# A change to a kernel

A Trainium2 kernel in raw Bass. Each change is traced through the code before it is run; then its result is given, and at the end why.

## The inputs

From the reference program:

~~~python
kernel_name = 'mk_adj_preln_d4_adj_r2_0abb9e'
~~~

The reference program's inputs, by name, type and shape:

~~~text
x: float32 [2048, 128]
adj: float32 [2048, 2048]
L0_gnn_W: float32 [128, 128]
L0_gnn_b: float32 [128]
L1_gnn_W1: float32 [64, 128]
L1_gnn_W2: float32 [64, 64]
L1_gnn_W3: float32 [64, 128]
L1_gnn_U1: float32 [2, 128, 128]
L1_gnn_U2: float32 [2, 128, 128]
L1_gnn_ln_g: float32 [128]
L1_gnn_ln_b: float32 [128]
L2_gnn_W: float32 [128, 128]
L3_gnn_weight: float32 [128, 128]
L3_gnn_bias: float32 [128]
~~~

## The kernel

This version passes the check below. Parts that the changes do not touch are left out, as marked.

~~~python
from contextlib import ExitStack, contextmanager
import numpy as np
import concourse.bass as bass
from concourse import mybir
ALU = mybir.AluOpType
ACT = mybir.ActivationFunctionType
AX = mybir.AxisListType
F32 = mybir.dt.float32
I32 = mybir.dt.int32
U8 = mybir.dt.uint8
P = 128
N = 2048
NT = N // P
DA = 64
BK = 512
G = BK // P
NB = NT // G
STEPS = 2
TOP_P = 0.9
LN_EPS = 1e-5
# ... lines 21 to 30 left out
UNIT = 2 * P
UNITS = N // UNIT
# ... lines 33 to 45 left out
W1T, W3T, W2T, U1T, U2T, L2WT, L3WT = 0, 1, 2, 3, 5, 7, 8
B0, LNG, LNB, B3 = 0, 1, 2, 3
class Steps:
    def __init__(self, eng, sem):
        self.eng, self.sem, self.base, self.n = eng, sem, 0, 0
    def put(self, ins):
        ins.then_inc(self.sem, 1)
        self.n += 1
    def wait(self, back=0):
        self.eng.wait_ge(self.sem, self.base + self.n - back)
# ... lines 56 to 58 left out
    def settle(self):
        self.eng.sem_inc(self.sem, 1)
        self.n += 1
    @contextmanager
    def loop(self, i, trips, each):
        at = self.base + self.n
        self.base, self.n = at + i * each, 0
        yield
        assert self.n == each, (self.n, each)
        self.base, self.n = at + trips * each, 0
def over(ap, shape):
    return ap.unsqueeze(2).to_broadcast(shape)
def gnn_kernel(nc, x, adj, W0, b0, W1, W2, W3, U1, U2, ln_g, ln_b, L2W, L3W, b3, out):
    x_rows = x.rearrange("(t p) c -> p t c", p=P)
    out_rows = out.rearrange("(t p) c -> p t c", p=P)
    adj_tiles = adj.rearrange("(t p) j -> p t j", p=P)
    keep_x1 = nc.dram_tensor("keep_x1", [N, P], F32).ap().rearrange("(t p) c -> p t c", p=P)
# ... lines 76 to 79 left out
    with ExitStack() as ctx:
        def sb(name, shape, dt=F32):
            return ctx.enter_context(nc.sbuf_tensor(name, shape, dt))
        def sem(name):
            return ctx.enter_context(nc.semaphore(name))
        AT = sb("AT", [P, UNITS, NT, UNIT])
        row = AT[:, :, :, :].rearrange("p u j c -> p (u j c)").rearrange("p (r n) -> p r n", n=N)
        EA = sb("EA", [P, G, N])
        EB = row[:, 0:G, :]
        K = sb("K", [P, NT, P])
        hr = sb("hr", [P, NT, P])
        R = sb("R", [P, NT, P])
        XT = sb("XT", [P, N])
        XR = XT[:, :].rearrange("p (t c) -> p t c", c=P)
        keys = K[0:DA, :, :].rearrange("p t c -> p (t c)")
        ST = [sb(f"ST{i}", [P, BK]) for i in range(2)]
        T = sb("T", [P, G, P])
        WT = sb("WT", [P, 9, P])
        BC = sb("BC", [P, 4, P])
        ident = sb("ident", [P, P])
# ... lines 100 to 116 left out
        xaT = row[:, 7, :]
# ... lines 118 to 125 left out
        nd = sb("nd", [P, NT])
        cs = sb("cs", [P, NT])
        es = sb("es", [P, NT])
        esc = sb("esc", [P, NT])
        Dn = sb("Dn", [P, NT])
# ... lines 131 to 133 left out
        sm = sb("sm", [P, 6, G])
        negmax = sb("negmax", [P, 2, G])
        mxv = sb("mxv", [P, 2])
        Z = sb("Z", [P, 2, G])
        ksum4 = sb("ksum4", [P, 4])
# ... lines 139 to 142 left out
        soft, num, den, pa, pb, ahead, seen8, after, f_old = [se[:, m, :] for m in range(9)]
# ... lines 144 to 165 left out
        h3_rows = [T, U[:, 3 * G:4 * G, :]]
        kept_pos = [U[:, G * (q + 1):G * (q + 2), :] for q in range(2)]
        hy = EA[:, 1, 2 * BK:2 * BK + 12 * NT].rearrange("p (m t) -> p m t", t=NT)
        sqj = EA[:, 3, 0:BK].rearrange("p (k c) -> p k c", c=P)
        hm = EA[:, 1, 2 * BK + 12 * NT:2 * BK + 13 * NT].bitcast(I32)
        PS = ctx.enter_context(nc.psum_tensor("PS", [P, 8, BK], F32))
        def bank(b):
            return PS[:, b, :]
        def halves(b):
# ... lines 175 to 191 stand in the diff
         af_out, out_ok, bc_dma, root_ok, z_summed, h3_sq, mx_sq, sure_steps,
         ksum_ok, mean_mm, mean_ok, lnz_ok, gap_ok, guess_steps, guess_ok,
         cs_ok, at_saved, un_half, un_st, un_t, un_row, un_pr, un_z, th_ok, sum_ok, roots_ok, fin_sq, bias_ok, h2_t, h2_st, hw_mm, x2_ok) = [sem(n) for n in names.split()]
# ... lines 195 to 200 stand in the diff
                    "act": (h_st, s_out, ps_st, mx_sb), "dve": (ps_row,)}
        def start_at_one(eng, name):
            for s in one_from[name]:
                eng.sem_inc(s, 1)
# ... lines 205 to 208 left out
        def natural(t):
            s = t % (2 * G)
            return EA[:, s, :] if s < G else EB[:, s - G, :]
# ... lines 212 to 217 stand in the diff
            return 2 * ((2 * G - 1) * (gi - gi // NB - 1) + G * m)
        block = ctx.enter_context(nc.Block())
        raw = hr
        small = [(W0s, W0), (BC[:, B0, :], b0.unsqueeze(0).to_broadcast([P, P])), (raw[0:DA, 0, :], W1),
                 (raw[0:DA, 1, :], W3), (raw[0:DA, 2, 0:DA], W2), (raw[:, 3, :], U1[0]), (raw[:, 4, :], U1[1]),
                 (raw[:, 5, :], U2[0]), (raw[:, 6, :], U2[1]), (raw[:, 7, :], L2W), (raw[:, 8, :], L3W)]
        def blk_tiles(i):
            return bass.ds(i * G, G)
        @block.sync
        def _(sp):
            for s in range(G):
# ... lines 229 to 239 stand in the diff
            sp.wait_ge(at_t, 4 * NT)
            sp.dma_start(EA[:, 3, :], deg_dram.rearrange("t p -> (t p)").unsqueeze(0).to_broadcast([P, N]))\
              .then_inc(deg_d2, 16)
# ... lines 243 to 251 stand in the diff
            for u in range(2 * UNITS + 1):
                if u < 2 * UNITS:
                    c = COLUMNS[u]
# ... lines 255 to 259 left out
                if 0 < u <= UNITS:
# ... lines 261 to 263 left out
                    sp.dma_start(keep_z[:, 2 * c:2 * c + 2, :], T[:, 2 * q:2 * q + 2, :]).then_inc(z_dma, 16)
            sp.wait_ge(z_dma, UNITS * 16)
            def back(u):
                sp.dma_start(AT[:, u, :, :], keep_at[:, u, :, :]).then_inc(at_back[u // 2], 16)
# ... lines 268 to 274 stand in the diff
            for t in range(G):
                if t == G - 1:
                    sp.wait_ge(z_summed, 1)
                natural_load(t)
            sp.wait_ge(sum_ok, sums_by(2 * NB - 1, 1) + 2 * (G - 1))
            for n, src in ((1, ln_g), (2, ln_b), (3, b3)):
                sp.dma_start(BC[:, n, :], src.unsqueeze(0).to_broadcast([P, P])).then_inc(bc_dma, 16)
# ... lines 282 to 361 left out
        def _(pe):
            def turn(dst, src):
                p = src.shape[0]
                return pe.transpose(dst, src, ident[0:p, 0:p])
            start_at_one(pe, "pe")
            pe.wait_ge(ident_ok, 1)
            with pe.Fori(0, NB) as i:
                for s in range(G):
                    t = i * G + s
                    pe.wait_ge(nat_in[s], 16 * (i + 1))
                    for b in range(4):
                        pe.wait_ge(at_out, 4 * t + b + 1)
                        for k in range(4):
                            j = 4 * b + k
                            tr = turn(bank(4 + b)[:, k * P:(k + 1) * P], EA[:, s, j * P:(j + 1) * P])
                        tr.then_inc(at_t, 1)
                    if s == 2:
                        pe.wait_ge(h_ready, i + 1)
                        pe.wait_ge(h_st, 1 + i)
                        for k in range(4):
                            tr = turn(bank(0)[:, k * P:(k + 1) * P], T[:, k, :])
                        tr.then_inc(h_t, 1)
                    if s == 3:
                        pe.wait_ge(h_st, 1 + i + 1)
                        pe.wait_ge(s_out, 1 + i)
                        pe.wait_ge(in_small, 16 * len(small))
                        for k in range(4):
                            mm = pe.matmul(bank(1)[:, k * P:(k + 1) * P], ST[0][:, k * P:(k + 1) * P], W0s,
                                           start=True, stop=True)
                        mm.then_inc(s_mm, 1)
            pe.wait_ge(at_out, 4 * NT + 4)
            turn(bank(4)[:, 0:DA], raw[0:DA, 0, :])
            turn(bank(4)[:, P:P + DA], raw[0:DA, 1, :])
            turn(bank(4)[0:DA, 2 * P:2 * P + DA], raw[0:DA, 2, 0:DA])
            turn(bank(4)[:, 3 * P:4 * P], raw[:, 3, :])
            for k in range(4):
                turn(bank(5)[:, k * P:(k + 1) * P], raw[:, 4 + k, :])
# ... lines 399 to 427 stand in the diff
                    pe.wait_ge(un_row, UNITS)
                if u > 0:
                    pe.wait_ge(un_st, u)
                    pe.wait_ge(un_row, min(u, UNITS))
                left = hr if p == 0 else Xf
                for j in range(NT):
                    if j % HALF == 0:
                        pe.wait_ge(slab_in[j // HALF], 16 * (u + 1))
                    mm = pe.matmul(bank(6)[:, 2 * P:4 * P], left[:, j, :], slab[:, j, :],
                                   start=(j == 0), stop=(j == NT - 1))
                    if j == HALF - 1:
                        mm.then_inc(un_half, 1)
# ... lines 440 to 443 left out
                mm.then_inc(un_half, 1)
            def unit_rows(u):
# ... lines 446 to 448 left out
                if p == 0:
                    for k in range(2):
                        tr = turn(bank(6)[:, (2 + k) * P:(3 + k) * P], st[:, k * P:(k + 1) * P])
                    tr.then_inc(un_t, 1)
                if u > 0:
                    pe.wait_ge(un_z, u)
                for k in range(2):
                    mm = pe.matmul(bank(7)[:, (2 + k) * P:(3 + k) * P], st[:, k * P:(k + 1) * P], WT[:, U1T + p, :],
# ... lines 457 to 465 stand in the diff
                    pe.wait_ge(s_out, 1 + NB)
                    pe.wait_ge(deg_s, 1)
# ... lines 468 to 473 stand in the diff
                src = XT if step == 0 else xaT
                gi = NB * step + g
                if gi - 1 in BOTH:
                    pe.wait_ge(exp_ok, G * gi)
                if gi > 0:
                    pe.wait_ge(q_out, gi)
                if gi > 2:
                    pe.wait_ge(z_ok, G * (gi if g == 0 else gi - 2))
                issued = units_by(NB * step + (1 if g == 3 else 0))
                if g == 2:
                    issued += min(G, UNITS_IN[NB * step])
                if issued > 0:
                    pe.wait_ge(un_z, issued)
                pe.matmul(bank(7)[0:DA, :], WT[:, W1T, 0:DA], src[:, g * BK:(g + 1) * BK], start=True, stop=True)\
                  .then_inc(t1_mm, 1)
                pe.wait_ge(t1_out, gi + 1)
                pe.matmul(bank(7)[0:DA, :], WT[0:DA, W2T, 0:DA], ST[0][0:DA, :], start=True, stop=True)\
                  .then_inc(q_mm, 1)
            def means(step, g):
                gi = NB * step + g
                pe.wait_ge(q_out, gi + 1)
                pe.wait_ge(ksum_ok, step + 1)
                if gi > 0:
                    pe.wait_ge(mean_ok, gi)
                for k in range(G):
# ... lines 499 to 504 stand in the diff
                if gi in BOTH:
                    used = G * gi + k - 1 if k > 1 else G * gi
                else:
                    used = G * gi + k
                if used > 0:
                    pe.wait_ge(exp_ok, used)
                if gi in BOTH and k == 1:
                    pe.wait_ge(mean_ok, gi + 1)
                for n in range(4):
                    mm = pe.matmul(bank(half(gi, k) + n), ST[1][0:DA, k * P:(k + 1) * P],
                                   keys[:, n * BK:(n + 1) * BK],
                                   start=True, stop=True)
                mm.then_inc(logits_ok, 1)
# ... lines 518 to 523 left out
            def result_turned(step, g, k):
# ... lines 525 to 530 left out
                src = xa_rows[:, G * g + k, :] if step == 0 else T[:, k, :]
                turn(bank(7)[:, 0:P], src).then_inc(ex_turned, 1)
            def projected(step, g, k):
                pe.wait_ge(exT_ok, G * (NB * step + g) + k + 1)
                aT = xaT[:, (G * g + k) * P:(G * g + k + 1) * P] if step == 0 else xa2T[:, k * P:(k + 1) * P]
                mm = pe.matmul(bank(7)[:, P:2 * P], aT, WT[:, U2T + step, :], start=True, stop=(step == 0))
# ... lines 537 to 539 left out
            def attend(step, g, k, between=None):
# ... lines 541 to 548 left out
                def turns(b):
# ... lines 550 to 554 left out
                    for n in range(4):
                        j = 4 * b + n
                        tr = turn(bank(4 + b % 2)[:, n * P:(n + 1) * P], cands[k][:, j * P:(j + 1) * P])
                    tr.then_inc(e_turned, 1)
                def mults(b):
# ... lines 560 to 563 left out
                    for n in range(4):
                        j = 4 * b + n
                        mm = pe.matmul(bank(6)[:, 0:P], stg[b % 2][:, n * P:(n + 1) * P], left[:, j, :],
# ... lines 567 to 581 left out
                mults(3)
                if k == G - 1:
# ... lines 584 to 603 stand in the diff
                for g in range(NB):
                    more = g < NB - 1
                    if g > 0 and more:
                        logits(step, g + 1, 1)
                    for k in range(G):
                        if g > 0:
                            attend(step, g - 1, k, (lambda: logits(step, g + 1, k + 1)) if more and 0 < k < G - 1 else None)
                        else:
                            if k > 0:
                                logits(step, 1, k)
# ... lines 614 to 625 left out
            def multiplied(t):
                here, count = natural_in(t)
                pe.wait_ge(here, count)
                pe.wait_ge(h2_ok, t // G + 1)
                for n in range(4):
                    mm = pe.matmul(bank(n), hr[:, t, :], natural(t)[:, n * BK:(n + 1) * BK],
# ... lines 632 to 655 left out
            def own_part(b):
                for k in range(4):
                    mm = pe.matmul(bank(b)[:, k * P:(k + 1) * P], XT[:, (b * G + k) * P:(b * G + k + 1) * P],
                                   WT[:, L2WT, :], start=True, stop=True)
                mm.then_inc(hw_mm, 1)
            def combined(i, part):
                q = i % 2
                if part == 0:
                    pe.wait_ge(ps_st, 1 + NB + i + 1)
                    pe.wait_ge(ps_row, 1 + NB + i)
                    for k in range(4):
                        tr = turn(bank(6)[:, k * P:(k + 1) * P], ST[q][:, k * P:(k + 1) * P])
                    tr.then_inc(ps_t, 1)
                elif part == 1:
                    pe.wait_ge(h3_ok, i + 1)
                    pe.wait_ge(x2_ok, NB)
                    for k in range(4):
                        tr = turn(bank(1)[:, k * P:(k + 1) * P], h3_rows[q][:, k, :])
                    tr.then_inc(h3_t, 1)
                else:
                    pe.wait_ge(h3_st, 1 + i)
                    pe.wait_ge(mx_sb, 1 + i)
                    for k in range(4):
                        mm = pe.matmul(bank(2)[:, k * P:(k + 1) * P], hs[:, k * P:(k + 1) * P], WT[:, L3WT, :],
                                       start=True, stop=True)
                    mm.then_inc(mx_mm, 1)
            PARTS = {1: 0, 11: 1, 14: 2}
            for i in range(NB):
                b = ORDER[i]
                pe.wait_ge(ps_st, 1 + NB + i - 1)
# ... lines 686 to 692 stand in the diff
                        own_part(ORDER[j // G])
                    if i > 0 and j in PARTS:
                        combined(i - 1, PARTS[j])
                mm.then_inc(ps_mm, 1)
            for part in range(3):
                combined(NB - 1, part)
            def last_rows(b):
                q = b % 2
                pe.wait_ge(ps_st, 1 + 2 * NB + b + 1)
                if b > 1:
                    pe.wait_ge(ps_row, 1 + 2 * NB + b - 1)
                    pe.wait_ge(fin_sq, G * (b - 1))
                for k in range(4):
                    tr = turn(bank(6 + q)[:, k * P:(k + 1) * P], ST[q][:, k * P:(k + 1) * P])
                tr.then_inc(ps_t, 1)
            for b in range(NB):
# ... lines 709 to 715 stand in the diff
                        last_rows(b - 1)
                mm.then_inc(ps_mm, 1)
            last_rows(NB - 1)
        @block.scalar
        def _(act):
            def settle():
                act.sem_inc(act_steps, 1)
            def copy(dst, src):
                return act.activation(dst, src, ACT.Copy)
            start_at_one(act, "act")
            act.preload_act_table_set("natural_log_exp_and_others")
# ... lines 727 to 735 stand in the diff
                        copy(AT[:, bass.ds(2 * i + s // 2, 1), 4 * b:4 * b + 4, s % 2 * P:s % 2 * P + P]
                             .rearrange("p u j c -> p (u j) c"), rows(4 + b)).then_inc(at_out, 1)
                    if s == 2:
                        act.wait_ge(h_t, 1 + i + 1)
                        act.wait_ge(s_mm, 1 + i)
                        copy(ST[0][:, :], bank(0)).then_inc(h_st, 1)
                    if s == 3:
                        act.wait_ge(s_mm, 1 + i + 1)
                        settle()
                        copy(R[:, blk_tiles(i), :], rows(1)).then_inc(s_out, 1)
            act.wait_ge(wt_t, 1)
            copy(WT[:, 0, 0:DA], bank(4)[:, 0:DA]).then_inc(wt_ok, 1)
            copy(WT[:, 1, 0:DA], bank(4)[:, P:P + DA]).then_inc(wt_ok, 1)
            copy(WT[0:DA, 2, 0:DA], bank(4)[0:DA, 2 * P:2 * P + DA]).then_inc(wt_ok, 1)
            copy(WT[:, 3, :], bank(4)[:, 3 * P:4 * P]).then_inc(wt_ok, 1)
            copy(WT[:, 4:8, :], rows(5)).then_inc(wt_ok, 1)
# ... lines 752 to 778 stand in the diff
                copy(ST[0][0:DA, :], bank(7)[0:DA, :]).then_inc(t1_out, 1)
                act.wait_ge(q_mm, gi + 1)
                copy(ST[1][0:DA, :], bank(7)[0:DA, :]).then_inc(q_out, 1)
            def unit_sums(u):
# ... lines 783 to 785 left out
                copy(unit_st[u % 2], bank(6)[:, 2 * P:4 * P]).then_inc(un_st, 1)
# ... lines 787 to 831 left out
            def sums_below(step, g, m, tiles):
# ... lines 833 to 838 left out
                for k in tiles:
                    for f, func in enumerate((ACT.Relu, ACT.Sign)):
                        if n > 1:
                            act.wait_ge(sum_ok, n - 1)
                        act.activation(act_junk[f], E[:, k, :], func, scale=-1.0, bias=th[:, k:k + 1],
                                       accum_out=below[:, f, k:k + 1]).then_inc(sum_ok, 1)
                        n += 1
            def attend(step, g, k, between=None):
                gi = NB * step + g
                def result_out(k):
                    c = G * gi + k
                    act.wait_ge(ex_turned, c + 1)
                    dst = xaT[:, (G * g + k) * P:(G * g + k + 1) * P] if step == 0 else xa2T[:, k * P:(k + 1) * P]
# ... lines 852 to 855 left out
                for b in range(4):
# ... lines 857 to 860 left out
                    copy(stg[b % 2], bank(4 + b % 2)).then_inc(e_copied, 1)
# ... lines 862 to 866 left out
                if step == 1 and g == 0 and k == 0:
                    act.wait_ge(z_dma, UNITS * 16)
                dst = xa_rows[:, G * g + k, :] if step == 0 else T[:, k, :]
                act.activation(dst, bank(6)[:, 0:P], ACT.Copy, scale=rS[:, g % 2, k:k + 1]).then_inc(ex_ok, 1)
# ... lines 871 to 883 stand in the diff
                queries(step, 1)
                u = sum(UNITS_IN[:NB * step])
                for g in range(NB):
                    last = sum(UNITS_IN[:NB * step + g + 1])
                    more = g < NB - 1
                    def unit_next():
                        nonlocal u
# ... lines 891 to 959 left out
            for b in range(NB):
# ... lines 961 to 967 left out
                for k in range(G):
                    act.activation(sqj[:, k, :], rows(6 + q)[:, k, :], ACT.Square,
                                   accum_out=sm[:, 0, k:k + 1]).then_inc(fin_sq, 1)
# ... lines 971 to 973 left out
        def _(dve):
            v = Steps(dve, dve_steps)
            GP = [P, G, P]
            def tt(o, x0, x1, op):
                return dve.tensor_tensor(o, x0, x1, op)
            def ts(o, x0, s1, op1, s2=None, op2=None):
                return dve.tensor_scalar(o, x0, s1, s2, op1, op2) if op2 is not None else \
                    dve.tensor_scalar(o, x0, s1, None, op1)
            def stt(o, x0, s, op0, x1, op1, **k):
# ... lines 983 to 1026 stand in the diff
            v(dve.reciprocal(ri[:, :], rs[:, :]))
# ... lines 1028 to 1069 stand in the diff
            more = [dve.alloc_register(f"more{i}") for i in range(4)]
            dve.reg_mov(rounds, 0)
            t_, lo, hi = new[:, 0, :], br[:, 0, :], br[:, 7, :]
            f_hi, weights = br[:, 5, :], br[:, 3:5, :]
            def twice(ap):
                return ap.unsqueeze(1).to_broadcast([P, 2, G])
# ... lines 1076 to 1082 left out
            def row_max(gi, k, odd=0):
                par, b = gi % 2, half(gi, odd)
                dve.wait_ge(logits_ok, G * gi + k + 1)
# ... lines 1086 to 1094 stand in the diff
                ts(mean, PS[:, 6, MEANS + G * par:MEANS + G * par + G], 1.0 / N, ALU.mult).then_inc(mean_ok, 1)
            def guess_gap(gi):
                par = gi % 2
                dve.wait_ge(mean_ok, gi + 1)
# ... lines 1099 to 1101 left out
                v(tt(gap, lnz, mean, ALU.subtract))
                v(ts(gap, gap, 1e-6, ALU.max, 30.0, ALU.min))
                tt(top_ln, gap, lnz, ALU.add).then_inc(gap_ok, 1)
            def guess_first(gi):
                q = guess_of[gi % 2]
                dve.wait_ge(exp_ok, G * gi + G)
# ... lines 1108 to 1141 left out
                def put(self, ins):
                    ins.then_inc(self.sem, 1)
                    self.n += 1
                def wait(self, back=0):
                    dve.wait_ge(self.sem, self.at + (self.n - back))
# ... lines 1147 to 1149 left out
                def settle(self):
                    dve.sem_inc(self.sem, 1)
                    self.n += 1
# ... lines 1153 to 1682 left out
~~~

## The check

Each version is built for the chip and then run in the instruction-level simulator with its race detector on. The run must end, and the outputs must be finite and agree with the reference within bounds. A version can fail by a data race, a semaphore race, a deadlock, NaN or inf, wrong values, a read of memory that it has not written, or a refusal by the build. The simulator fills memory that was never written with NaN and refuses most reads of bytes that still belong to an earlier tile. The race detector takes semaphore waits and drains, with what follows from them, as order. Queue order serves between TensorE's matmuls and transposes, except in the row-tile case below; on another engine it does not order a compute instruction's write after an earlier compute instruction's read, whatever the distance. It also counts as data races, when nothing orders them, two engines on one PSUM bank and 32-partition quadrant, reads included; two matmuls from different row tiles of one tiling mode into one bank and quadrant; and two Pool instructions in which different Q7 cores both read or both write the same 16 partitions, the cores being counted from each operand's start partition. A wait on an engine's compute instruction covers its earlier compute instructions. Most reads of SBUF or PSUM bytes last written under another tensor's name are refused, padding included.

## Change 1, to the kernel above

~~~diff
--- before.py
+++ after.py
@@ -175,17 +175,17 @@
             return PS[:, b, :].rearrange("p (a c) -> p a c", c=UNIT)
         def rows(b):
             return PS[:, b, :].rearrange("p (k c) -> p k c", c=P)
-        names = """in_x in_small ident_ok expo_ok wt_t wt_ok nat_sum at_t at_out pw_in pw_out h_ready h_t h_st
+        names = """in_x in_small ident_ok expo_ok wt_t wt_ok nat_sum nat_act at_t at_out pw_in pw_out h_ready h_t h_st
             s_mm s_out nd_ok deg_t deg_s deg_d1 deg_d2 y_ok ps_mm ps_st ps_t ps_u ps_row ps_z z_dma
-            sums x1_dma late_in dve_steps act_steps pool_steps k_mm k_out t1_mm t1_out q_mm q_out
+            sums x1_ok late_in dve_steps act_steps pool_steps k_mm k_out t1_mm t1_out q_mm q_out
             logits_ok negmax_ok exp_ok round_steps kept_ok e_turned e_copied ex_mm ex_ok
             ex_turned exT_ok z_mm z_ok m_mm h2_ok m_st m_t xc_ok xc_t xc_st xc_mm h3_ok h3_t h3_st
             mx_mm mx_sb af_in af_out out_ok bc_dma root_ok z_summed h3_sq mx_sq
             sure_steps ksum_ok mean_mm mean_ok lnz_ok gap_ok guess_steps guess_ok
             cs_ok at_saved un_half un_st un_t un_row un_pr un_z th_ok sum_ok roots_ok fin_sq bias_ok h2_t h2_st hw_mm x2_ok"""
-        (in_x, in_small, ident_ok, expo_ok, wt_t, wt_ok, nat_sum, at_t, at_out, pw_in, pw_out,
+        (in_x, in_small, ident_ok, expo_ok, wt_t, wt_ok, nat_sum, nat_act, at_t, at_out, pw_in, pw_out,
          h_ready, h_t, h_st, s_mm, s_out, nd_ok, deg_t, deg_s, deg_d1, deg_d2, y_ok, ps_mm, ps_st,
-         ps_t, ps_u, ps_row, ps_z, z_dma, sums, x1_dma, late_in, dve_steps, act_steps, pool_steps,
+         ps_t, ps_u, ps_row, ps_z, z_dma, sums, x1_ok, late_in, dve_steps, act_steps, pool_steps,
          k_mm, k_out, t1_mm, t1_out, q_mm, q_out, logits_ok, negmax_ok, exp_ok, round_steps,
          kept_ok, e_turned, e_copied, ex_mm, ex_ok, ex_turned, exT_ok, z_mm, z_ok,
          m_mm, h2_ok, m_st, m_t, xc_ok, xc_t, xc_st, xc_mm, h3_ok, h3_t, h3_st, mx_mm, mx_sb, af_in,
@@ -195,6 +195,7 @@
         slab_in = [sem(f"slab_in{i}") for i in range(2)]
         nat_in = [sem(f"nat_in{i}") for i in range(G)]
         nat_eb = [sem(f"nat_eb{i}") for i in range(G)]
+        x1_dma = [sem(f"x1_dma{i}") for i in range(NB)]
         at_back = [sem(f"at_back{i}") for i in range(NB)]
         out_done = [sem(f"out_done{i}") for i in range(2)]
         one_from = {"pe": (s_mm, h_t, ps_t, xc_mm, mx_mm, h3_t),
@@ -212,6 +213,11 @@
         def natural_in(t):
             s = t % (2 * G)
             return (nat_in[s], 16 * (NB + 1 + t // (2 * G))) if s < G else (nat_eb[s - G], 16 * (1 + t // (2 * G)))
+        def summed_by_act(t):
+            return t % (2 * G) == 2 * G - 1
+        def row_sum_done(t):
+            by_act = sum(summed_by_act(s) for s in range(t + 1))
+            return (nat_act, by_act) if summed_by_act(t) else (nat_sum, t + 1 - by_act)
         def half(gi, k):
             return 4 * (k % 2) if gi in BOTH else 0
         def sums_by(gi, m=0):
@@ -229,11 +235,11 @@
                 sp.dma_start(EA[:, s, :], adj_tiles[:, s, :]).then_inc(nat_in[s], 16)
                 if s == 0:
                     sp.dma_start(K[:, :, :], x_rows).then_inc(in_x, 16)
-            with sp.Fori(1, NB) as i:
-                for s in range(G):
-                    sp.wait_ge(at_t, (i * G + s - G + 1) * 4)
-                    sp.wait_ge(nat_sum, i * G + s - G + 1)
-                    sp.dma_start(EA[:, s, :], adj_tiles[:, bass.ds(i * G + s, 1), :]).then_inc(nat_in[s], 16)
+            for t in range(G, NT):
+                done, count = row_sum_done(t - G)
+                sp.wait_ge(at_t, 4 * (t - G + 1))
+                sp.wait_ge(done, count)
+                sp.dma_start(EA[:, t % G, :], adj_tiles[:, t, :]).then_inc(nat_in[t % G], 16)
             sp.wait_ge(deg_s, 1)
             sp.dma_start(deg_dram, ST[1][0:NT, 0:P]).then_inc(deg_d1, 16)
             sp.wait_ge(deg_d1, 16)
@@ -243,9 +249,9 @@
             sp.wait_ge(at_out, 4 * NT + 4)
             with sp.Fori(0, UNITS) as u:
                 sp.dma_start(keep_at[:, bass.ds(u, 1), :, :], AT[:, bass.ds(u, 1), :, :]).then_inc(at_saved, 16)
-            with sp.Fori(0, NB) as i:
-                sp.wait_ge(h_ready, NB + i + 1)
-                sp.dma_start(keep_x1[:, blk_tiles(i), :], K[:, blk_tiles(i), :]).then_inc(x1_dma, 16)
+            for b in range(NB):
+                sp.wait_ge(x1_ok, b + 1)
+                sp.dma_start(keep_x1[:, b * G:(b + 1) * G, :], K[:, b * G:(b + 1) * G, :]).then_inc(x1_dma[b], 16)
             sp.wait_ge(at_saved, 16 * UNITS)
             sp.wait_ge(cs_ok, 1)
             sp.wait_ge(ps_mm, NB)
@@ -268,7 +274,8 @@
             def natural_load(t):
                 sp.dma_start(natural(t), adj_tiles[:, t, :]).then_inc(natural_in(t)[0], 16)
             sp.wait_ge(exp_ok, 2 * NT)
-            sp.wait_ge(x1_dma, 16 * NB)
+            for b in range(NB):
+                sp.wait_ge(x1_dma[b], 16)
             sp.dma_start(K[:, :, :], keep_x1).then_inc(late_in, 16)
             sp.wait_ge(kept_ok, 2 * NB - 1)
             sp.dma_start(z1r, keep_z).then_inc(late_in, 16)
@@ -399,29 +406,14 @@
             turn(bank(6)[:, 0:P], raw[:, 8, :]).then_inc(wt_t, 1)
             pe.wait_ge(nd_ok, 1)
             turn(bank(2)[0:NT, 0:P], nd[:, :]).then_inc(deg_t, 1)
-            def passes(p, left, unit_diagonal):
-                def rows_out(b, q):
-                    pe.wait_ge(ps_st, 1 + NB * p + b + 1)
-                    pe.wait_ge(ps_row, 1 + NB * p + b)
-                    for k in range(4):
-                        tr = turn(bank(6)[:, k * P:(k + 1) * P], ST[q][:, k * P:(k + 1) * P])
-                    tr.then_inc(ps_t, 1)
-                for i in range(NB // 2):
-                    for q in range(2):
-                        b = 2 * i + q
-                        pe.wait_ge(ps_st, 1 + NB * p + 2 * i)
-                        for j in range(NT):
-                            mm = pe.matmul(halves(4 + q), left[:, j, :], AT[:, 2 * b:2 * b + 2, j, :],
-                                           start=(j == 0), stop=(j == NT - 1))
-                            if unit_diagonal and j == 0:
-                                for k in range(4):
-                                    pe.matmul(bank(4 + q)[:, k * P:(k + 1) * P],
-                                              left[:, 4 * b + k, :],
-                                              ident[:, :], start=False, stop=False)
-                            if q == 1 and j == 3:
-                                rows_out(2 * i, 0)
-                        mm.then_inc(ps_mm, 1)
-                    rows_out(2 * i + 1, 1)
+            def first_rows(b):
+                q = b % 2
+                pe.wait_ge(ps_st, 1 + b + 1)
+                if b > 0:
+                    pe.wait_ge(ps_row, 1 + b)
+                for k in range(4):
+                    tr = turn(bank(6)[:, k * P:(k + 1) * P], ST[q][:, k * P:(k + 1) * P])
+                tr.then_inc(ps_t, 1)
             def unit_sums(u):
                 p, c = u // UNITS, COLUMNS[u]
                 if u == UNITS:
@@ -457,9 +449,7 @@
                                    start=True, stop=True)
                 mm.then_inc(un_pr, 1)
             pe.wait_ge(wt_ok, 6)
-            pe.wait_ge(y_ok, 1)
-            passes(0, R, True)
-            for b in range(NB):
+            def hr_turned(b):
                 pe.wait_ge(h_ready, NB + b + 1)
                 if b == 0:
                     pe.wait_ge(h_st, 1 + NB)
@@ -468,6 +458,35 @@
                 for k in range(4):
                     tr = turn(bank(b)[:, k * P:(k + 1) * P], hr[:, 4 * b + k, :])
                 tr.then_inc(h_t, 1)
+            def keys_of(n):
+                pe.wait_ge(h_st, 1 + NB + n + 1)
+                pe.matmul(bank(n)[0:DA, :], WT[:, W3T, 0:DA], XT[:, n * BK:(n + 1) * BK],
+                          start=True, stop=True).then_inc(k_mm, 1)
+            def first_query():
+                pe.matmul(bank(7)[0:DA, :], WT[:, W1T, 0:DA], XT[:, 0:BK], start=True, stop=True).then_inc(t1_mm, 1)
+            def second_query():
+                pe.wait_ge(t1_out, 1)
+                pe.matmul(bank(7)[0:DA, :], WT[0:DA, W2T, 0:DA], ST[0][0:DA, :], start=True, stop=True)\
+                  .then_inc(q_mm, 1)
+            MEANWHILE = {3: lambda: first_rows(2), 4: lambda: hr_turned(0), 5: lambda: hr_turned(1),
+                         7: lambda: keys_of(0), 8: lambda: keys_of(1), 9: first_query}
+            for b in range(NB):
+                if b > 1:
+                    pe.wait_ge(ps_st, 1 + b - 1)
+                for j in range(NT):
+                    if b == 0 and j % G == 0:
+                        pe.wait_ge(y_ok, j // G + 1)
+                    mm = pe.matmul(halves(4 + b % 2), R[:, j, :], AT[:, 2 * b:2 * b + 2, j, :],
+                                   start=(j == 0), stop=(j == NT - 1))
+                    if 0 < b < NB - 1 and j == 3:
+                        first_rows(b - 1)
+                    if b == NB - 1 and j in MEANWHILE:
+                        MEANWHILE[j]()
+                mm.then_inc(ps_mm, 1)
+            hr_turned(2)
+            first_rows(NB - 1)
+            second_query()
+            keys_of(2)
             def units_by(gi):
                 return sum(UNITS_IN[:gi])
             def queries(step, g):
@@ -499,6 +518,9 @@
                     mm = pe.matmul(bank(6)[:, MEANS + G * (gi % 2) + k:MEANS + G * (gi % 2) + k + 1],
                                    ST[1][0:DA, k * P:(k + 1) * P], ksum[0:DA, :], start=True, stop=True)
                 mm.then_inc(mean_mm, 1)
+            def logit_part(k, n):
+                return pe.matmul(bank(4 * k + n), ST[1][0:DA, k * P:(k + 1) * P], keys[:, n * BK:(n + 1) * BK],
+                                 start=True, stop=True)
             def logits(step, g, k):
                 gi = NB * step + g
                 pe.wait_ge(q_out, gi + 1)
@@ -584,20 +606,34 @@
                     result_turned(step, g, k)
                     projected(step, g, k)
             for step in range(STEPS):
-                src = XT if step == 0 else xaT
-                for n in range(4):
-                    if step == 0:
-                        pe.wait_ge(h_st, 1 + NB + n + 1)
-                    elif n == 0:
-                        pe.wait_ge(exp_ok, NT)
-                        pe.wait_ge(exT_ok, NT)
-                    pe.matmul(bank(n)[0:DA, :], WT[:, W3T, 0:DA], src[:, n * BK:(n + 1) * BK],
-                              start=True, stop=True).then_inc(k_mm, 1)
-                queries(step, 0)
-                means(step, 0)
-                pe.wait_ge(k_out, 4 * (step + 1))
-                for k in range(G):
-                    logits(step, 0, k)
+                if step == 0:
+                    pe.wait_ge(q_out, 1)
+                    for n in range(3):
+                        pe.wait_ge(k_out, n + 1)
+                        logit_part(0, n)
+                        if n < 2:
+                            logit_part(1, n)
+                    hr_turned(3)
+                    keys_of(3)
+                    pe.wait_ge(k_out, 4)
+                    logit_part(0, 3).then_inc(logits_ok, 1)
+                    logit_part(1, 3)
+                    means(0, 0)
+                    pe.wait_ge(mean_ok, 1)
+                    logit_part(1, 2).then_inc(logits_ok, 1)
+                    for k in range(2, G):
+                        logits(0, 0, k)
+                else:
+                    pe.wait_ge(exp_ok, NT)
+                    pe.wait_ge(exT_ok, NT)
+                    for n in range(4):
+                        pe.matmul(bank(n)[0:DA, :], WT[:, W3T, 0:DA], xaT[:, n * BK:(n + 1) * BK],
+                                  start=True, stop=True).then_inc(k_mm, 1)
+                    queries(step, 0)
+                    means(step, 0)
+                    pe.wait_ge(k_out, 4 * (step + 1))
+                    for k in range(G):
+                        logits(step, 0, k)
                 queries(step, 1)
                 means(step, 1)
                 logits(step, 1, 0)
@@ -686,7 +722,7 @@
                 pe.wait_ge(at_back[b], 16 if b == 1 else 32)
                 for j in range(NT):
                     if i == 0 and j % G == 0:
-                        pe.wait_ge(y_ok, 2 + j // G)
+                        pe.wait_ge(y_ok, NB + 1 + j // G)
                     mm = pe.matmul(halves(4 + i % 2), R[:, j, :], AT[:, 2 * b:2 * b + 2, j, :],
                                    start=(j == 0), stop=(j == NT - 1))
                     if i == 0 and j % G == G - 1:
@@ -709,7 +745,7 @@
                 pe.wait_ge(ps_st, 1 + 2 * NB + b - 1)
                 for j in range(NT):
                     if j % G == 0:
-                        pe.wait_ge(y_ok, 2 + NB + j // G)
+                        pe.wait_ge(y_ok, 2 * NB + 1 + j // G)
                     mm = pe.matmul(halves(4 + b % 2), XR[:, j, :], AT[:, 2 * b:2 * b + 2, j, :],
                                    start=(j == 0), stop=(j == NT - 1))
                     if b > 0 and j == 3:
@@ -727,9 +763,16 @@
             for dst, src in small:
                 act.dma_start(dst, src).then_inc(in_small, 16)
             act.sem_inc(at_out, 4)
-            with act.Fori(0, NB) as i:
+            row_junk = ST[1][:, :].bitcast(U8)
+            for i in range(NB):
                 for s in range(G):
                     t = i * G + s
+                    if summed_by_act(t):
+                        done, count = row_sum_done(t)
+                        act.wait_ge(nat_in[s], 16 * (i + 1))
+                        if count > 1:
+                            act.wait_ge(done, count - 1)
+                        act.activation(row_junk, EA[:, s, :], ACT.Copy, accum_out=nd[:, t:t + 1]).then_inc(done, 1)
                     for b in range(4):
                         act.wait_ge(at_t, 4 * t + b + 1)
                         settle()
@@ -752,27 +795,45 @@
             copy(WT[:, 8, :], bank(6)[:, 0:P]).then_inc(wt_ok, 1)
             act.wait_ge(deg_t, 1)
             copy(ST[1][0:NT, 0:P], bank(2)[0:NT, 0:P]).then_inc(deg_s, 1)
-            def block_out(p, i, q, waits):
-                b = 2 * i + q
-                act.wait_ge(ps_mm, NB * p + b + 1)
-                for s, v in waits:
-                    act.wait_ge(s, 1 + v + 2 * i)
-                copy(ST[q][:, :], bank(4 + q)).then_inc(ps_st, 1)
-            act.wait_ge(deg_d1, 16)
-            with act.Fori(0, NB // 2) as i:
-                for n in range(8):
-                    j = 8 * i + n
-                    col = AT[:, :, bass.ds(j, 1), :].rearrange("p u j c -> p u (j c)")
-                    act.activation(EA[:, n % 2, :].rearrange("p (u c) -> p u c", c=UNIT), col, ACT.Copy, accum_out=cs[:, bass.ds(j, 1)])\
-                       .then_inc(sums, 1)
-                    if n % 2 == 1:
-                        act.wait_ge(sums, 8 * i + n + 1)
-                        settle()
-                for q in range(2):
-                    block_out(0, i, q, [(ps_t, 0)])
-            for b in range(NB):
+            def column_sums(j0, j1):
+                for j in range(j0, j1):
+                    if j > 1:
+                        act.wait_ge(sums, j - 1)
+                    act.activation(EA[:, j % 2, :].rearrange("p (u c) -> p u c", c=UNIT), AT[:, :, j, :], ACT.Copy,
+                                   accum_out=cs[:, j:j + 1]).then_inc(sums, 1)
+            def first_out(b):
+                act.wait_ge(ps_mm, b + 1)
+                act.wait_ge(ps_t, 1 + b - 1)
+                copy(ST[b % 2][:, :], bank(4 + b % 2)).then_inc(ps_st, 1)
+            def hr_turned(b):
                 act.wait_ge(h_t, 1 + NB + b + 1)
                 copy(XT[:, b * BK:(b + 1) * BK], bank(b)).then_inc(h_st, 1)
+            def keys_of(step, n):
+                act.wait_ge(k_mm, 4 * step + n + 1)
+                act.activation(keys[:, n * BK:(n + 1) * BK], bank(n)[0:DA, :], ACT.Copy,
+                               accum_out=ksum4[0:DA, n:n + 1]).then_inc(k_out, 1)
+            act.wait_ge(deg_d1, 16)
+            SUMS_BY = (0, 6, 11, 16)
+            for b in range(NB - 1):
+                column_sums(SUMS_BY[b], SUMS_BY[b + 1])
+                first_out(b)
+            hr_turned(0)
+            hr_turned(1)
+            for n in range(2):
+                act.wait_ge(x1_dma[n], 16)
+                keys_of(0, n)
+            act.wait_ge(t1_mm, 1)
+            copy(ST[0][0:DA, :], bank(7)[0:DA, :]).then_inc(t1_out, 1)
+            first_out(NB - 1)
+            hr_turned(2)
+            act.wait_ge(q_mm, 1)
+            copy(ST[1][0:DA, :], bank(7)[0:DA, :]).then_inc(q_out, 1)
+            for n in range(2, NB):
+                if n == 3:
+                    hr_turned(3)
+                act.wait_ge(x1_dma[n], 16)
+                keys_of(0, n)
+            act.wait_ge(sums, NT)
             def queries(step, g):
                 gi = NB * step + g
                 act.wait_ge(t1_mm, gi + 1)
@@ -871,13 +932,10 @@
                 if k == G - 1:
                     result_out(k)
             for step in range(STEPS):
-                if step == 0:
-                    act.wait_ge(x1_dma, 16 * NB)
-                for n in range(4):
-                    act.wait_ge(k_mm, 4 * step + n + 1)
-                    act.activation(keys[:, n * BK:(n + 1) * BK], bank(n)[0:DA, :], ACT.Copy,
-                                   accum_out=ksum4[0:DA, n:n + 1]).then_inc(k_out, 1)
-                queries(step, 0)
+                if step == 1:
+                    for n in range(4):
+                        keys_of(1, n)
+                    queries(step, 0)
                 for k in range(G):
                     exponential(step, 0, k)
                 guess(step, 0)
@@ -983,44 +1041,42 @@
                 return dve.scalar_tensor_tensor(out=o, in0=x0, scalar=s, in1=x1, op0=op0, op1=op1, **k)
             def total(o, x0, op=ALU.add):
                 return dve.tensor_reduce(o, x0, AX.X, op)
-            def centred(dst, src):
-                v.settle()
-                v(total(sm[:, 0, :], src))
-                v(ts(sm[:, 1, :], sm[:, 0, :], 1.0 / P, ALU.mult))
-                v(tt(dst, src, over(sm[:, 1, :], GP), ALU.subtract))
-            def variance(c, sq, q=0):
-                v(tt(sq, c, c, ALU.mult))
-                v(total(sm[:, 0, :], sq))
-                ts(sm[:, 2 + 2 * q, :], sm[:, 0, :], 1.0 / P, ALU.mult, LN_EPS, ALU.add).then_inc(pw_in, 1)
-            def scaled(c, count, q=0):
+            def squares(c, sq):
+                for k in range(G):
+                    v.put(stt(sq[:, k, :], c[:, k, :], 1.0, ALU.mult, c[:, k, :], ALU.mult,
+                              accum_out=sm[:, 0, k:k + 1]))
+                v.wait()
+                ts(sm[:, 2, :], sm[:, 0, :], 1.0 / P, ALU.mult, LN_EPS, ALU.add).then_inc(pw_in, 1)
+            def scaled(dst, c, count):
                 dve.wait_ge(pw_out, count)
-                v(tt(c, c, over(sm[:, 3 + 2 * q, :], GP), ALU.mult))
-            def normed(src, sq, count):
-                centred(T[:, :, :], src)
-                variance(T[:, :, :], sq)
-                scaled(T[:, :, :], count)
+                for k in range(G):
+                    v.put(ts(dst[:, k, :], c[:, k, :], sm[:, 3, k:k + 1], ALU.mult, 0.0, ALU.max))
+                v.wait()
+                dve.sem_inc(h_ready, 1)
             start_at_one(dve, "dve")
             v.put(dve.memset(ones[:, :], 1.0))
             v(dve.memset(fl[:, :], 0))
             dve.wait_ge(in_x, 16)
             dve.wait_ge(expo_ok, 2)
             sq_early = XT[:, BK:2 * BK].rearrange("p (k c) -> p k c", c=P)
-            with dve.Fori(0, NB) as i, v.loop(i, NB, 12):
+            for i in range(NB):
                 for s in range(G):
                     t = i * G + s
-                    dve.wait_ge(nat_in[s], 16 * (i + 1))
-                    v.settle()
-                    total(nd[:, bass.ds(t, 1)], EA[:, s, :]).then_inc(nat_sum, 1)
+                    if not summed_by_act(t):
+                        dve.wait_ge(nat_in[s], 16 * (i + 1))
+                        total(nd[:, t:t + 1], EA[:, s, :]).then_inc(nat_sum, 1)
                     if s == 0:
                         dve.wait_ge(h_t, 1 + i)
-                        centred(T[:, :, :], K[:, blk_tiles(i), :])
+                        xb = K[:, i * G:(i + 1) * G, :]
+                        v(total(sm[:, 0, :], xb))
+                        v(ts(sm[:, 1, :], sm[:, 0, :], 1.0 / P, ALU.mult))
+                        v(tt(T[:, :, :], xb, over(sm[:, 1, :], GP), ALU.subtract))
                     if s == 1:
-                        variance(T[:, :, :], sq_early)
+                        squares(T, sq_early)
                     if s == 2:
-                        scaled(T[:, :, :], i + 1)
-                        v(ts(T[:, :, :], T[:, :, :], 0.0, ALU.max))
-                        dve.sem_inc(h_ready, 1)
-            dve.wait_ge(nat_sum, NT)
+                        scaled(T, T, i + 1)
+            for done, count in (row_sum_done(NT - 2), row_sum_done(NT - 1)):
+                dve.wait_ge(done, count)
             dve.sem_inc(nd_ok, 1)
             v(ts(rs[:, :], nd[:, :], 1.0, ALU.add))
             dve.sem_inc(pw_in, 2)
@@ -1028,42 +1084,54 @@
             n = NB + 2
             dve.wait_ge(pw_out, n - 1)
             dve.wait_ge(s_out, 1 + NB)
-            tt(R[:, :, :], R[:, :, :], over(Dn[:, :], [P, NT, P]), ALU.mult).then_inc(y_ok, 1)
+            for b in range(NB):
+                Rb = R[:, b * G:(b + 1) * G, :]
+                tt(Rb, Rb, over(Dn[:, b * G:(b + 1) * G], GP), ALU.mult).then_inc(y_ok, 1)
+            dve.wait_ge(s_mm, 1 + NB)
+            dve.wait_ge(y_ok, NB)
+            v(tt(XR, R[:, :, :], over(Dn[:, :], [P, NT, P]), ALU.mult))
+            v(tt(XR, XR, BC[:, B0, :].unsqueeze(1).to_broadcast([P, NT, P]), ALU.add))
+            dve.wait_ge(wt_ok, 6)
+            v(tt(WT[:, L2WT, :], WT[:, L2WT, :], ident[:, :], ALU.add))
+            v(ts(WT[:, L2WT, :], WT[:, L2WT, :], 0.45, ALU.mult))
             dve.wait_ge(deg_d2, 16)
             dve.wait_ge(at_out, 4 * NT + 4)
-            dve.wait_ge(s_mm, 1 + NB)
             sq_mid = EA[:, 2, 0:BK].rearrange("p (k c) -> p k c", c=P)
             junk0 = EA[:, 2, BK:2 * BK].bitcast(U8).rearrange("p (u c) -> p u c", c=UNIT)
             degrees = EA[:, 3, :].rearrange("p (u c) -> p u c", c=UNIT)
-            def edges(j):
-                col = AT[:, :, bass.ds(j, 1), :].rearrange("p u j c -> p u (j c)")
-                v(stt(junk0, col, 1.0, ALU.mult, degrees, ALU.mult, accum_out=es[:, bass.ds(j, 1)]))
-            EARLY = 4
-            with dve.Fori(0, EARLY) as j, v.loop(j, EARLY, 1):
-                edges(j)
-            with dve.Fori(0, NB) as i, v.loop(i, NB, 12):
-                edges(EARLY + i)
-                dve.wait_ge(ps_t, 1 + i + 1)
-                dve.wait_ge(h_t, 1 + NB)
-                v(tt(T[:, :, :], rows(6), over(Dn[:, blk_tiles(i)], GP), ALU.mult))
+            last_junk = T[:, :, :].rearrange("p k c -> p (k c)").bitcast(U8).rearrange("p (u c) -> p u c", c=UNIT)
+            def edges(j0, j1):
+                for j in range(j0, j1):
+                    v(stt(junk0 if j < NT - 1 else last_junk, AT[:, :, j, :], 1.0, ALU.mult, degrees, ALU.mult, accum_out=es[:, j:j + 1]))
+            EDGES_BY = (4, 7, 10, 12, 13)
+            edges(0, EDGES_BY[0])
+            dve.wait_ge(h_t, 1 + NB)
+            for b in range(NB):
+                xb = K[:, b * G:(b + 1) * G, :]
+                dve.wait_ge(ps_t, 1 + b + 1)
+                for k in range(G):
+                    t = b * G + k
+                    v.put(stt(T[:, k, :], rows(6)[:, k, :], Dn[:, t:t + 1], ALU.mult, XR[:, t, :], ALU.add))
+                v.wait()
                 dve.sem_inc(ps_row, 1)
-                v(tt(T[:, :, :], T[:, :, :], BC[:, 0, :].unsqueeze(1).to_broadcast(GP), ALU.add))
-                xb = K[:, blk_tiles(i), :]
-                v(stt(xb, T[:, :, :], 0.0, ALU.max, xb, ALU.add))
-                normed(xb, sq_mid, n + 1 + i)
-                v(ts(hr[:, blk_tiles(i), :], T[:, :, :], 0.0, ALU.max))
-                dve.sem_inc(h_ready, 1)
+                for k in range(G):
+                    v.put(stt(xb[:, k, :], T[:, k, :], 0.0, ALU.max, xb[:, k, :], ALU.add,
+                              accum_out=sm[:, 0, k:k + 1]))
+                v.wait()
+                dve.sem_inc(x1_ok, 1)
+                v(ts(sm[:, 1, :], sm[:, 0, :], 1.0 / P, ALU.mult))
+                v(tt(T[:, :, :], xb, over(sm[:, 1, :], GP), ALU.subtract))
+                squares(T, sq_mid)
+                scaled(hr[:, b * G:(b + 1) * G, :], T, n + 1 + b)
+                edges(EDGES_BY[b], EDGES_BY[b + 1])
             n += NB
-            with dve.Fori(EARLY + NB, NT) as j, v.loop(j - (EARLY + NB), NT - EARLY - NB, 1):
-                edges(j)
-            dve.wait_ge(wt_ok, 6)
-            v(tt(WT[:, L2WT, :], WT[:, L2WT, :], ident[:, :], ALU.add))
-            v(ts(WT[:, L2WT, :], WT[:, L2WT, :], 0.45, ALU.mult))
-            dve.wait_ge(sums, NT)
-            v(dve.reciprocal(es[:, :], es[:, :]))
-            dve.sem_inc(cs_ok, 1)
-            tt(cs[:, :], cs[:, :], es[:, :], ALU.mult).then_inc(pw_in, 1)
-            n += 1
+            def edge_degrees():
+                nonlocal n
+                dve.wait_ge(sums, NT)
+                v(dve.reciprocal(es[:, :], es[:, :]))
+                dve.sem_inc(cs_ok, 1)
+                tt(cs[:, :], cs[:, :], es[:, :], ALU.mult).then_inc(pw_in, 1)
+                n += 1
             rounds = dve.alloc_register("rounds")
             sures = dve.alloc_register("sures")
             dve.reg_mov(sures, 0)
@@ -1086,9 +1154,14 @@
                 v(dve.tensor_reduce(mxv[:, odd:odd + 1], PS[:, b:b + 4, :], AX.XY, ALU.max))
                 ts(negmax[:, par, bass.ds(k, 1)], mxv[:, odd:odd + 1], -1.0, ALU.mult).then_inc(negmax_ok, 1)
             def row_maxima(gi):
-                with dve.Fori(0, G // 2) as i, v.loop(i, G // 2, 2):
-                    for q in range(2):
-                        row_max(gi, 2 * i + q, q)
+                for k in range(G):
+                    row_max(gi, k, k % 2)
+                    if gi == 0 and k == 1:
+                        edges(EDGES_BY[NB], NT - 1)
+                    if gi == 0 and k == 2:
+                        edges(NT - 1, NT)
+                if gi == 0:
+                    edge_degrees()
             def logit_mean(gi):
                 par = gi % 2
                 dve.wait_ge(mean_mm, gi + 1)
~~~

### Trace

1. The hunks in order.
- Names: `nat_act` and `x1_ok` are added; `x1_dma` becomes a list of four.
- Helpers `summed_by_act` and `row_sum_done`.
- SP: tile loads unrolled over EA slots; `keep_x1` is stored per block on `x1_ok`, and the K reload waits for all four `x1_dma`.
- The first logits are split by `logit_part`. The `y_ok` counts move to `NB + 1` and `2 * NB + 1`.
- ACT: two row sums into `row_junk` (ST[1]); column sums into EA[:, 0:2]; new order of copies.
- DVE: `squares` and `scaled`, XR in XT, x1 with accumulators, edge sums moved partly into `row_maxima(0)`, `edge_degrees` after it.

2. Row sums. `summed_by_act` holds for t = 7 and 15. `row_sum_done(3)` = (nat_sum, 4), (7) = (nat_act, 1), (14) = (nat_sum, 14), (15) = (nat_act, 2). The load of t=11 into EA slot 3 waits at_t 32 and nat_act 1, so both readers of t=7 are covered. DVE makes 14 sums, matching the wait on 14. Could two loads share one nat_in count? The load of t waits for the sum of t-4, which itself waited for that load, so no.

3. `row_junk` is 512 fp32 = 2048 U8, the length of EA's row. Its second write waits nat_act 1. The next writer of ST[1] is the degree copy, behind deg_t, which is behind nd_ok, which is behind nat_act 2. That copy's DMA is waited for by `act.wait_ge(deg_d1, 16)`.

4. First norm on DVE. `total(sm[:, 0, :], xb)` overwrites sm 0, last read by the `pw_in` instruction; `scaled` waited pw_out afterwards, so the read is ordered. The four accumulators in `squares` fill four separate columns, and `v.wait()` stands before the read. T is rewritten only after h_t 1+i, so the PE's transposes have ended. `Steps.__call__` is left out; its use shows put followed by wait.

5. Arithmetic of the removed diagonal. The old pass added R' = Dn·R through ident. Now XR = Dn·R' + b0, and T = Dn·(A R') + XR, the same sum. The multiply into XR waits `y_ok, NB`, which orders it behind the R writes. b0 is covered: PE waited in_small before its s_mm increment, and DVE waits `s_mm, 1 + NB`.

6. Is XR overwritten too early? ACT's `hr_turned(b)` writes XT[:, 512b:512b+512], exactly XR tiles 4b..4b+3. It waits h_t 1+NB+b+1, behind h_ready NB+b+1, which DVE raises after block b has read those tiles. Closed for b=0, 1 and 3 alike.

7. Does hr still hold staged weights when DVE writes it? `dve.wait_ge(wt_ok, 6)` stands before block 0, and all six copies follow the PE transposes of raw. The L2WT scaling also lies behind that wait.

8. K overwritten by keys. `keys[:, n*BK:...]` covers the partitions 0-63 of x1 block n. ACT waits x1_dma[n] = 16, so the store has read it. DVE still reads xb after x1_ok, for the centring; ACT's k_mm n+1 lies behind h_st, h_t and h_ready of block n, so that read is over too.

9. PSUM and staging in pass 0. ps_st starts at 1. At b=2 PE waits ps_st 2, so first_out(0) has emptied bank 4; at b=3 it waits 3, so bank 5 is empty. `first_out(b)` waits ps_t b: for b=3, transposes 0 and 1 are done and ST[1] is free. `first_rows(b)` waits ps_row 1+b before bank 6 is reused; block 0 needs only wt_ok 6, waited just above. The query copy into ST[0] follows t1_mm, issued after first_rows(2) on PE, so ST[0]'s reader is covered. ST[1] in turn follows q_mm, behind first_rows(3).

10. Is there a cycle in the weave? In the last pass: j=3 needs first_out(2), after ACT's 16 column sums. j=4 and 5 need DVE blocks 0 and 1; j=7 and 8 need ACT's two XT copies, which come next on ACT. ACT then wants k_mm 1 and 2, x1_dma[0] and [1], and t1_mm from j=9: all already issued or independent. ACT's first_out(3) wants ps_mm 4, and PE reaches that without ACT. hr_turned(2) needs block 2, fed by first_rows(2). first_rows(3) needs ps_st 5; keys_of(2) needs ACT's hr_turned(2), issued after that. ACT's q_mm is raised before keys_of(2). No cycle.

11. First logits. Parts write banks 0 and 4, 1 and 5, 2, then hr_turned(3) and keys_of(3) use bank 3, then parts write 3 and 7. Banks 0-3 are each behind k_out n+1; bank 4 behind first_out(2), bank 5 behind first_out(3), bank 7 behind q_out 1. Bank 6 takes the means after h_ready NB+4, so DVE's last rows(6) read is over; `pe.wait_ge(mean_ok, 1)` precedes part (1, 2) in bank 6. The increments still total one per k, in order. ACT's hr_turned(3) comes after its keys 2, matching PE. BOTH's definition is left out; the bank choice 4*k fits `half` if 0 is in it.

12. Edge sums late. Which bytes do they share with gi=0's exponentials? If these write EA slot k, slots 0 and 1 were column-sum junk, behind `act.wait_ge(sums, NT)`. Slot 2 (junk0) is finished with by edges 13 and 14, waited before row_max(2) raises negmax_ok 3; slot 3 (degrees) is read by edge 15 before negmax_ok 4. Edge 15's junk goes to T: 4·128·4 = 2048 bytes, an exact fit, with T idle since block 3. AT is still intact: SP's overwriting loads stand behind `cs_ok`, raised after all edges and sums NT. The exponential's destination is left out, but both arrangements hold.

13. mxv in the unrolled `row_maxima`: k=2 rewrites mxv[:, 0], read by k=0's negmax. logits_ok 3 is behind exp_ok 1, behind negmax_ok 1. Closed.

14. Does moving `edge_degrees` close a ring? Its pw_in now comes after row_max(0, 3). logits k>0 need mean_ok, and the means need ksum_ok. If the Pool made ksum after the cs power, this would hang; the owner of ksum_ok and the Pool block are left out, so this stays the open risk. `nonlocal n` is legal and pw_in order is kept. Later passes expect y_ok 5.. and 9.., consistent with four increments from the first pass.

15. Weighing. No printed line gives a fault. The riskiest new access is edges 13-15 running beside the exponentials, closed by their place before negmax_ok 3 and 4. The remaining doubt is a hidden dependency on the delayed pw_in, which would show as a deadlock. The forecast is a pass.

Verdict before the run: it passes the check (chance of passing: 80 in 100).

### Result

The version passed the check. It also gave the right result on a Trainium2 chip.

## Why change 1 passed

A near version failed with a data race:

~~~text
RaceCondition: Single-core race (core 0)
WRITE(EA) without proper synchronization with prior op WRITE(EA) which is DVE instruction #174, but this WRITE is only synchronized with DVE instructions through #173.
Prior Instruction I-5247 : DVE TensorScalarPtr out=[dt.uint8@EA_set+18432:[[32768, 128], [1, 2048]], dt.float32@es_set+15:[[16, 128], [1, 1]]] in=[dt.float32@AT_set+3840:[[32768, 128], [4096, 8], [1, 256]], 1, dt.float32@EA_set+6144:[[8192, 128], [1, 2048]]] op0=AluOpType.mult reverse0=False op1=AluOpType.mult reverse1=False apply_transpose=False is_tensor_scalar_addr=False is_scalar_tensor_tensor=True is_tensor_tensor_scan=False negate_second_output=False  update:S[dve_steps]++1
[cut]
~~~

From that version to this one:

~~~diff
--- before.py
+++ after.py
@@ -1100,7 +1100,8 @@
             junk0 = EA[:, 2, BK:2 * BK].bitcast(U8).rearrange("p (u c) -> p u c", c=UNIT)
             degrees = EA[:, 3, :].rearrange("p (u c) -> p u c", c=UNIT)
+            last_junk = T[:, :, :].rearrange("p k c -> p (k c)").bitcast(U8).rearrange("p (u c) -> p u c", c=UNIT)
             def edges(j0, j1):
                 for j in range(j0, j1):
-                    v(stt(junk0, AT[:, :, j, :], 1.0, ALU.mult, degrees, ALU.mult, accum_out=es[:, j:j + 1]))
+                    v(stt(junk0 if j < NT - 1 else last_junk, AT[:, :, j, :], 1.0, ALU.mult, degrees, ALU.mult, accum_out=es[:, j:j + 1]))
             EDGES_BY = (4, 7, 10, 12, 13)
             edges(0, EDGES_BY[0])
~~~

The easiest place to break is the last edge sum. `if gi == 0 and k == 2:` runs `edges(NT - 1, NT)`, that is j=15, after `row_max` has raised negmax_ok for k=2. An exponential waiting on that count may already be writing EA.

The near version still sent j=15's output to `junk0`. Its message names that instruction: `es_set+15`, AT offset 3840 = 15·256, output at `EA_set+18432`. As bytes, 18432 = 2·8192 + 2048, which is EA slot 2 from column BK. The later EA write was ordered only through DVE instruction #173, and the edge sum is #174. That writer is likely the exponential for k=2; the message does not print it.

Here `junk0 if j < NT - 1 else last_junk` moves the output into T: 4·128·4 = 2048 bytes, unused since block 3's norm. Edges 13 and 14 keep `junk0` and run before `row_max(0, 2)`, hence before negmax_ok 3. Edge 15 still reads `degrees` in slot 3, before negmax_ok 4.

The deciding rule comes from the message and the code: a wait on an engine's compute instruction covers its compute instructions up to the one that signals, not the next.

The trace in hindsight. Step 12 decided it: it places edges 13 and 14 before negmax_ok 3, sends edge 15's output to T and keeps its slot 3 read before negmax_ok 4. The near version's race is the one those lines exclude. Its closing words, that "both arrangements hold", go too far: `EB = row[:, 0:G, :]` lies in AT, which edges 13 to 15 still read, so exponentials written there could race with them; the message's WRITE(EA) fits the EA arrangement alone. 

Steps 12 and 13 rest partly on the left-out exponential: its destination and its wait on negmax. Step 11 assumes 0 is in BOTH, and step 4 relies on the unprinted `Steps.__call__`. Step 14 left open whether the Pool makes ksum only after the delayed `edge_degrees` power; the pass rules out that deadlock.

To carry over. When scratch-writing work on one engine is moved between the signals that release another engine into the same buffer, check for each moved instruction, scratch output included, whether it comes before the signal that frees those bytes.
